# A change to a kernel

A Trainium2 kernel in raw Bass. Each change is traced through the code before it is run; then its result is given, and at the end why.

## The inputs

From the reference program:

~~~python
kernel_name = 'mk_xattn_ffn_d2_seqx_r8_2553f0'
~~~

The reference program's inputs, by name, type and shape:

~~~text
x: float32 [16, 64, 256]
ctx_512: float32 [16, 64, 64]
L0_ffn_router_w: float32 [8, 256]
L0_ffn_gate_w: float32 [8, 512, 256]
L0_ffn_up_w: float32 [8, 512, 256]
L0_ffn_down_w: float32 [8, 256, 512]
L1_xattn_Wq: float32 [2048, 256]
L1_xattn_w_kc_q: float32 [16, 128, 192]
L1_xattn_w_kc_kv: float32 [16, 128, 64]
L1_xattn_W_qr: float32 [16, 192, 64]
L1_xattn_W_kr: float32 [16, 64, 64]
L1_xattn_Wo: float32 [256, 2048]
L1_ffn_weight: float32 [256, 256]
L1_ffn_scale: float32 [256]
L1_ffn_expert_masks: float32 [32, 256, 256]
L1_ffn_router_w: float32 [32, 256]
~~~

## The kernel

This version passes the check below. Parts that the changes do not touch are left out, as marked.

~~~python
from contextlib import ExitStack
import numpy as np
import concourse.bass as bass
from concourse import mybir
F32, F32R, BF16, I16, I32, U32 = mybir.dt.float32, mybir.dt.float32r, mybir.dt.bfloat16, mybir.dt.int16, mybir.dt.int32, mybir.dt.uint32
ALU, ACT, AX = mybir.AluOpType, mybir.ActivationFunctionType, mybir.AxisListType
P = 128
NT = 8
H = 256
S = 64
NPAIR = 16
NKV = 8
# ... lines 13 to 24 left out
NE_D = 32
PACK = 8
B_BITS = 3
NPAIR_D = NE_D + NT - 1
# ... lines 29 to 40 left out
MASKS_EACH = 4
UNITS = [(0, 0), (0, 1), (2, 0), (2, 1), (1, 0), (1, 1)]
SBUF_BASE, SBUF_END = 16512, 229344
C_IOTA, C_ROW, C_TILE, C_KCOS, C_KSIN, C_QCOS = 0, 128, 129, 137, 201, 265
C_W = C_QCOS + 3 * 2 * S
# ... lines 46 to 76 left out
def build(nc, x, ctx_in, cst_in, sel_in, kv_in, router_w, ffn_w, fold_in,
          weight_t, scale, masks_t, router_dt, out):
    with ExitStack() as ctx:
        places = {}
        place = [SBUF_BASE]
        def sb(name, shape, dt=F32):
            n = int(np.prod(shape[1:])) * (2 if dt == BF16 else 4)
            at = place[0]
            place[0] = (at + n + 31) // 32 * 32
            places[name] = at
            return nc.alloc_sbuf_tensor_at(name, shape, dt, offset=at)
# ... lines 88 to 91 left out
        bank = [ctx.enter_context(nc.psum_tensor(f"bank{i}", [P, 512], F32)) for i in range(8)]
# ... lines 93 to 95 left out
        cst = sb("cst", [P, C_W])
# ... lines 97 to 104 left out
        ones = sb("ones", [P, P])
        ones_b = sb("ones_b", [P, P], BF16)
        before = sb("before", [P, P], BF16)
# ... lines 108 to 187 left out
        WE = sb("WE", [P, NE_D, 2 * H])
# ... lines 189 to 191 left out
        for u in range(NU):
            place[0] = places["WE"] + MASKS_EACH * FOLD_SLOT[u] * 4 * 2 * H
            end = place[0] + MASKS_EACH * 4 * 2 * H
            AW_hi.append(sb(f"AW_hi{u}", [P, 2, 2 * QD], F32R))
            AW_lo.append(sb(f"AW_lo{u}", [P, 2, 2 * QD], F32R))
            AW_full.append(over(f"AW_full{u}", f"AW_lo{u}", [P, 2, 2 * QD], F32))
            MW.append(sb(f"MW{u}", [P, 2, 2 * P]))
            assert place[0] <= end
        assert places["AW_hi1"] >= y_end
        folds = []
        for i, at in enumerate((b_place, places["xq32"], c_last + 4 * (F_W + R_W), c_last + 8 * (F_W + R_W), c_last,
                                b_place + 4 * (F_W + R_W), kvr_place)):
            place[0] = at
            folds.append(sb(f"fold{i}", [P, F_W + R_W]))
        assert places["fold3"] + 4 * (F_W + R_W) <= SBUF_END and places["fold1"] + 4 * (F_W + R_W) <= places["xg0"]
        assert places["fold6"] + 4 * (F_W + R_W) <= places["kvr2"]
        folds.append(folds[0])
        f_rot = [f[:, F_W:F_W + R_W] for f in folds]
        def fold_part(u, lo, n):
            return folds[u][:, lo:lo + 2 * n].rearrange("p (h n) -> p h n", h=2)
        f_wq, f_kcq, f_wo, f_kv = ([fold_part(u, lo, n) for u in range(NU)] for lo, n in ((0, H), (2 * H, QD), (2 * H + 2 * QD, H), (4 * H + 2 * QD, S)))
        place[0] = b_place
        roped = [sb(f"roped{i}", [P, 2, 512]) for i in range(4)]
        assert place[0] <= places["VW"]
        place[0] = kvr_place
        roped += [sb(f"roped{i}", [P, 2, 512]) for i in range(4, NUNIT)]
        assert place[0] <= places["kvr2"]
        place[0] = c_last
        w_raw = sb("w_raw", [P, 2, H])
        wT = sb("wT", [P, 2 * H])
        o_scale = sb("o_scale", [P, H])
        rdT = sb("rdT", [P, 2, NE_D])
        rd_c = sb("rd_c", [P, 2, NE_D])
        xT = [sb(f"xT{i}", [P, 2 * P]) for i in range(2)]
        pT_d = [sb(f"pT_d{i}", [P, 2 * P]) for i in range(2)]
        assert place[0] <= SBUF_END - 2 * 4 * NT * H
        place[0] = b_place
        pay = sb("pay", [P, NT, PAY])
        assert place[0] <= places["VW"]
        place[0] = places["VW"]
        dg = sb("dg", [P, NT, PAY])
        assert place[0] <= places["XNT_hi"]
        place[0] = places["XNT_hi"]
        acc = sb("acc", [P, NT, H])
        assert place[0] <= places["qrT"]
        place[0] = places["XN"]
        l_d = sb("l_d", [P, NT, NE_D])
# ... lines 239 to 247 stand in the diff
        slot_block = sb("slot_block", [P, NT], U32)
        first_e = sb("first_e", [P, NT])
        turns_at = sb("turns_at", [P, NT])
        row_id = sb("row_id", [P, NT])
        row_e = sb("row_e", [P, NT])
        pair_b = sb("pair_b", [P, 8 * NGROUP])
        packed = sb("packed", [P, 8 * NGROUP // PACK])
        pair_bi = sb("pair_bi", [P, 8 * NGROUP // PACK], U32)
        s_row = sb("s_row", [P, NT])
        s_rest = sb("s_rest", [P, 2, NT])
        s_parts = sb("s_parts", [P, 3, NT], BF16)
        s_sorted = sb("s_sorted", [P, NT])
        owner_d = sb("owner_d", [P, NT], U32)
        final_at = sb("final_at", [P, NT - 1], U32)
        less_top = sb("less_top", [P, NT])
        minus_half = sb("minus_half", [P, NT])
        l_sum = sb("l_sum", [P, NT])
        top_w = sb("top_w", [P, NT])
        l_exp = sb("l_exp", [P, NT, NE_D])
        assert place[0] <= places["XNT"]
        place[0] = places["qrT"]
        at_row_d = sb("at_row_d", [P, NT, P], BF16)
        of_block_d = sb("of_block_d", [P, 3, NT, NT], BF16)
        of_scale_d = sb("of_scale_d", [P, NT, 3, NT], BF16)
        at_pair = sb("at_pair", [P, 8 * NGROUP, NT - 1])
        row_w = sb("row_w", [P, NT, NE_D])
        assert place[0] <= places["probT"]
        place[0] = places["XNT"]
        dgT = sb("dgT", [P, NT, 2 * P])
        pT_d += xT
        assert place[0] <= SBUF_END
        x_tok = nc.dram_tensor("x_tok", (NT * P, PAY), F32).ap()
        x_rows = nc.dram_tensor("x_rows", (NT * P, XROW // 2), U32).ap()
        y_rows = nc.dram_tensor("y_rows", ((2 * NT + NBLK) * P, H), F32).ap()
        ctx_loaded, cst_loaded, out_stored = sem("ctx_loaded"), sem("cst_loaded"), sem("out_stored")
        rows_in = [sem(f"rows_in{i}") for i in range(NT // 2)]
        sel_loaded = sem("sel_loaded")
        consts_built, bconsts_built = sem("consts_built"), sem("bconsts_built")
        a_cleared, qn_ready, q_turned, qT_ready = sem("a_cleared"), sem("qn_ready"), sem("q_turned"), sem("qT_ready")
        nat_ready, nat_read = sem("nat_ready"), sem("nat_read")
        mx_ready, mx_turned, mxT_ready = sem("mx_ready"), sem("mx_turned"), sem("mxT_ready")
        scores_ready, probs_ready = sem("scores_ready"), sem("probs_ready")
        probs_turned, turned_read, table_loaded = sem("probs_turned"), sem("turned_read"), sem("table_loaded")
        pv_ready, pv_read, o_turned = sem("pv_ready"), sem("pv_read"), sem("o_turned")
        att_read, x1_ready = sem("att_read"), sem("x1_ready")
        dve_chain, pool_chain = sem("dve_chain"), sem("pool_chain")
# ... lines 294 to 323 left out
        l_ready, l_copied, hot_d_ready, counted_d = (sem(n) for n in ("l_ready", "l_copied", "hot_d_ready", "counted_d"))
        scales_ready, l_summed, centred, x_tok_stored = (sem(n) for n in ("scales_ready", "l_summed", "centred", "x_tok_stored"))
        pairs_ready, one_hots_ready, one_hots_summed, owner_d_ready = (
            sem(n) for n in ("pairs_ready", "one_hots_ready", "one_hots_summed", "owner_d_ready"))
# ... lines 328 to 331 left out
        dg_turned, dgT_ready, pT_ready, z_ready, z_added = (sem(n) for n in ("dg_turned", "dgT_ready", "pT_ready", "z_ready", "z_added"))
# ... lines 333 to 337 left out
        def inverse_root(dve, link, lo=0, hi=NT):
# ... lines 339 to 345 left out
        def positions(dve, link, R, start):
# ... lines 347 to 352 left out
            link(dve.tensor_scalar(blk, blk, MAGIC, MAGIC, ALU.add, ALU.subtract))
            link(dve.scalar_tensor_tensor(lo, blk, -float(P), pos, ALU.mult, ALU.add))
            link(dve.tensor_tensor(R.of_block[:, 0], blk[:, :, None].to_broadcast([P, n, R.n_blk]),
                                   cst[:, None, C_IOTA:C_IOTA + R.n_blk].to_broadcast([P, n, R.n_blk]), ALU.is_equal))
            for k in range(R.choices):
                c = slice(k * NT, (k + 1) * NT)
                dve.tensor_tensor(R.of_block[:, 1, c], R.of_block[:, 0, c],
                                  cst[:, C_TILE:C_TILE + NT, None].to_broadcast([P, NT, R.n_blk]), ALU.mult)
            dve.tensor_scalar(R.of_block[:, 2], R.of_block[:, 0], cst[:, C_ROW:C_ROW + 1], None, ALU.mult)
            for k in range(R.choices):
                c = slice(k * NT, (k + 1) * NT)
                dve.tensor_tensor(R.at_row[:, c], lo[:, c, None].to_broadcast([P, NT, P]),
                                  cst[:, None, C_IOTA:C_IOTA + P].to_broadcast([P, NT, P]), ALU.is_equal).then_inc(spots_ready, 1)
# ... lines 366 to 373 left out
        def count(pe, hot_of, n_e, B, done):
            hot = hot_of[:].rearrange("p t e -> p (t e)")
            n = NT * n_e
            for back in range(NT):
                pe.matmul(B[:, back * n_e:n], (ones_b if back else before)[:], hot[:, 0:n - back * n_e],
                          start=back == 0, stop=back == NT - 1, skip_group_check=True)
            for t in range(NT):
                mm = pe.matmul(B[:, n:n + n_e], ones_b[:], hot[:, t * n_e:(t + 1) * n_e],
                               start=t == 0, stop=t == NT - 1, skip_group_check=True)
# ... lines 383 to 396 left out
        def best(dve, link, R):
# ... lines 398 to 400 left out
            for t in range(NT):
                ins = dve.max_index(R.top_i[:, t, :], R.top[:, t, :], R.logits[:, t, :])
            link(ins)
        def mark(dve, link, R):
            link(dve.tensor_copy(R.top_f[:], R.top_i[:, :, 0:R.choices]))
            for k in range(R.choices):
                link(dve.tensor_tensor(R.hot[:, k], R.top_f[:, :, k:k + 1].to_broadcast([P, NT, R.n_e]),
                                       cst[:, None, C_IOTA:C_IOTA + R.n_e].to_broadcast([P, NT, R.n_e]), ALU.is_equal))
        @block.sync
        def _(sp):
# ... lines 411 to 426 left out
            sp.dma_start(cst[:], cst_in).then_inc(cst_loaded, 16)
# ... lines 428 to 467 left out
        def _(pool):
# ... lines 469 to 472 left out
            pool.memset(ones[:], 1.0).then_inc(consts_built, 1)
# ... lines 474 to 476 left out
            pool.memset(ones_b[:], 1.0).then_inc(bconsts_built, 1)
# ... lines 478 to 482 left out
            for dst, src in ((kvr2[:], ctx2), (kvr[:, :, 0, :], ctxn)):
                n = src.shape[1]
                r = rot[:, 0:n, :]
                cos = cst[:, None, C_KCOS:C_KCOS + S].to_broadcast([P, n, S])
                sin = cst[:, None, C_KSIN:C_KSIN + S].to_broadcast([P, n, S])
# ... lines 488 to 492 left out
            link(pool.tensor_scalar(spare[:], cst[:, C_IOTA:C_IOTA + NBLK], float(P), float(2 * NT * P), ALU.mult, ALU.add))
# ... lines 494 to 546 left out
        def _(pe):
# ... lines 548 to 561 left out
            def natural(t):
# ... lines 563 to 566 left out
                for kvhalf in range(2):
                    for bb in range(2):
                        for kvl in range(4):
                            mm = pe.matmul(bank[kvl][64 * bb:64 * bb + 64, kvhalf * 4 * S:(kvhalf + 1) * 4 * S],
                                           qT[t % 2][32 * kvl:32 * kvl + 32, kvhalf, bb * S:(bb + 1) * S],
                                           keys(t, kvl, bb, kvhalf), start=kvhalf == 0, stop=False, skip_group_check=True)
# ... lines 573 to 579 left out
            def total(e):
                pe.wait_ge(w_summed, e + 1)
                pe.wait_ge(mxT_ready, e + 1)
                pe.matmul(bank[7][:, 3 * P:3 * P + 3], ones[:], w_sum[e % 2][:], start=True, stop=True).then_inc(w_total, 1)
            def less_max(t):
                pe.wait_ge(mxT_ready, t + 1)
                pe.wait_ge(nat_read, 4 * t + 4)
                for kvl in range(4):
                    pe.matmul(bank[kvl][:], mxT[t % 2][:], negsel[:, kvl, :], start=False, stop=True,
                              skip_group_check=True).then_inc(scores_ready, 1)
# ... lines 590 to 814 left out
            def to_keys_outer(u, g):
# ... lines 816 to 819 left out
                for r in range(2):
                    for h, n, at in ((0, g, 0), (1, 2 + g, 192)):
                        pe.matmul(bank[2 + g][half(h, g) * S:(half(h, g) + 1) * S, :], MW[u][:, r, at:at + S], roped[n][:, r, :],
                                  start=r == 0, stop=False, skip_group_check=True)
            def to_keys_middle(u):
                pe.wait_ge(roped_ready, NUNIT * u + NUNIT + 2)
                pe.sem_inc(pe_waited, 1)
                for r in range(2):
                    for g in range(2):
                        for h in range(2):
                            at, to = h * S, half(h, g) * S
                            mm = pe.matmul(bank[2 + g][to:to + S, :], MW[u][at:at + S, r, S + at:2 * S + at], roped[4 + g][at:at + S, r, :],
                                           start=False, stop=r == 1, skip_group_check=True)
# ... lines 833 to 844 left out
                                       start=True, stop=True)
                mm.then_inc(s_ready, 1)
            def turn_probs(u):
                pe.wait_ge(prob_ready, 2 * u + 2)
                for t in range(NT):
                    if t % 4 == 0:
                        pe.wait_ge(ctxT_ready, 2 * u + t // 4 + 1)
                    mm = pe.transpose(bank[6 + t // 4][:, (t % 4) * P:(t % 4 + 1) * P], prob[:, t].rearrange("p h l -> p (h l)"), identf[:])
                    if t % 4 == 3:
                        mm.then_inc(prob_turned, 1)
            def contexts(u):
                pe.wait_ge(probT_ready, 2 * u + 2)
                pe.sem_inc(pe_waited, 1)
                for n in range(NT):
                    if n == NT // 2:
                        settle(mm, 2 * u + (3 if u < NU - 1 else 2))
                    lo, hi = (0, NT) if n < NT // 2 else (NT, 0)
                    for h, b in ((0, lo + 2 * (n % 4)), (1, hi + 2 * (n % 4)), (0, hi + 2 * (n % 4) + 1), (1, lo + 2 * (n % 4) + 1)):
                        at = place_of(h, b) * S
                        mm = pe.matmul(bank[6 + b // NT][h * S:(h + 1) * S, (b % NT) * S:(b % NT + 1) * S], kvr2[at:at + S, b, :],
                                       probT[at:at + S, b * S:(b + 1) * S], start=True, stop=True)
                mm.then_inc(c_ready, 1)
            pe.wait_ge(A_copied, 2 * (NU - 2))
            pe.wait_ge(V_done, NU)
            pe.wait_ge(M_copied, 2 * (NU - 2))
            pe.wait_ge(kvrT_ready, 2)
            for h in range(NT // 2):
                if h == 0:
                    pe.wait_ge(XN_ready, 2)
                if h == NT // 4:
                    pe.wait_ge(XN_acted, NT // 2)
                for k in range(2):
                    for t in range(2):
                        mm = pe.transpose(bank[h][:, (2 * k + t) * P:(2 * k + t + 1) * P],
                                          XN[:, 2 * h + t, k * P:(k + 1) * P], identf[:])
                mm.then_inc(rows_turned, 1)
            pe.wait_ge(XNT_split, NT // 4)
            def project_out(t, lo, hi):
                if t >= 4:
                    pe.wait_ge(x3_ready, t - 3)
                for u in range(lo, hi):
                    mm = pe.matmul(bank[t % 4][:, 0:H], ctxT[:, u, t * P:(t + 1) * P], VW[:, u, :], start=u == 0, stop=u == NU - 1)
                if hi == NU:
                    mm.then_inc(o_ready, 1)
            def count_d(t):
# ... lines 890 to 897 stand in the diff
                pe.wait_ge(x3_ready, t + 1)
                if t >= 2:
                    pe.wait_ge(xT_ready, t - 1)
                for k in range(2):
                    mm = pe.transpose(bank[4 + t % 2][:, k * P:(k + 1) * P], pay[:, t, H + k * P:H + (k + 1) * P], identf[:])
                mm.then_inc(x3_turned, 1)
            def route(t):
                pe.wait_ge(xT_ready, t + 1)
                pe.wait_ge(rd_ready, 1)
                if t >= 1:
                    pe.wait_ge(l_copied, t)
                for k in range(2):
                    mm = pe.matmul(bank[6][:, 0:NE_D], xT[t % 2][:, k * P:(k + 1) * P], rd_c[:, k, :], start=k == 0, stop=k == 1)
                mm.then_inc(l_ready, 1)
            project(0, 0)
            project(0, 1)
            for u in range(NU):
                project(u, 2)
                project(u, 3)
                project(u, 4)
                to_keys_outer(u, 0)
                project(u, 5)
                to_keys_outer(u, 1)
                to_keys_middle(u)
                if u + 1 < NU:
                    project(u + 1, 0)
                    project(u + 1, 1)
                else:
                    pe.wait_ge(ctxT_ready, 2 * NU - 2)
                    project_out(0, 0, NU - 2)
                if u:
                    turn_probs(u - 1)
                scores(u)
                if u:
                    contexts(u - 1)
            project_out(1, 0, NU - 2)
            project_out(2, 0, NU - 2)
            turn_probs(NU - 1)
            project_out(3, 0, NU - 2)
            contexts(NU - 1)
            pe.wait_ge(ctxT_ready, 2 * NU + 2)
            pe.wait_ge(d_loaded, 48)
            for k in range(2):
                mm = pe.matmul(bank[7][:, 0:NE_D], ones[:], rdT[:, k, :], start=k == 0, stop=k == 1)
            mm.then_inc(rd_summed, 1)
            for t in range(4):
                project_out(t, NU - 2, NU)
                if t >= 1:
                    turn_x3(t - 1)
                if t >= 2:
                    route(t - 2)
            for t in range(4, NT):
                project_out(t, 0, NU // 2)
                turn_x3(t - 1)
                if t == 4:
                    route(2)
                if t >= 5:
                    count_d(t - 5)
                if t >= 6:
                    count_d(t - 3)
                project_out(t, NU // 2, NU)
                route(t - 1)
            turn_x3(NT - 1)
            count_d(5)
# ... lines 962 to 969 stand in the diff
            mm.then_inc(one_hots_summed, 1)
            def turn_rows_d(b):
                pe.wait_ge(*rows_back(b))
                if b >= 2:
                    pe.wait_ge(dgT_ready, b - 1)
                for k in range(2):
# ... lines 976 to 982 stand in the diff
                mm.then_inc(one_hots_summed, 1)
            def blocks_of(i):
                return pe.value_load(pair_bi[0:1, bass.ds(i, 1)], min_val=0, max_val=(1 << B_BITS * PACK) - 1)
            pe.wait_ge(WE_ready, NE_D)
            pe.sem_inc(z_ready, 4)
            pe.wait_ge(pairs_ready, 1)
            words = [blocks_of(i) for i in range(3)]
            sort_scales()
            turn_rows_d(0)
            turn_rows_d(1)
            for j in range(NPAIR_D):
                i, r = divmod(j, PACK)
                b = (words[i] >> (B_BITS * r)) & (NT - 1)
                e = ((j + NE_D) - b) & (NE_D - 1)
                pe.wait_ge(pT_ready, j + 1)
                pe.wait_ge(z_added, j + 1)
                for k in range(2):
                    mm = pe.matmul(bank[4 + r % 4][:, 0:H], pT_d[r % 4][:, k * P:(k + 1) * P],
                                   WE_k[:, bass.ds(e, 1), k, :].rearrange("p a o -> p (a o)"), start=k == 0, stop=k == 1)
                mm.then_inc(z_ready, 1)
                if j + 2 < NT:
                    turn_rows_d(j + 2)
                if r == PACK // 2 and len(words) < NGROUP:
                    words.append(blocks_of(len(words)))
        @block.scalar
        def _(act):
            def queries(t):
                act.wait_ge(q_turned, t + 1)
                act.activation(qT[t % 2][:].rearrange("p k n -> p (k n)"), bank[7][:, 0:2 * P], ACT.Copy).then_inc(qT_ready, 1)
            def exp(t, kvl):
                act.wait_ge(scores_ready, 4 * t + kvl + 1)
                if t:
                    act.wait_ge(probs_turned, 4 * t - 3 + kvl)
                act.activation(pnat[kvl][:], bank[kvl][:], ACT.Exp).then_inc(probs_ready, 1)
            def unturn_probs(t, kvl):
                act.wait_ge(probs_turned, 4 * t + kvl + 1)
                if t:
                    act.wait_ge(pv_ready, 2 * t - 1 + kvl // 2)
                act.activation(pT[kvl][:], bank[4 + kvl % 2][:], ACT.Copy).then_inc(turned_read, 1)
            def magnitudes(e, m):
                if m == 0:
                    act.wait_ge(raw_loaded[e % 3], 16 * (e // 3) + 16)
                    if e >= 2:
                        act.wait_ge(w_total, e - 1)
# ... lines 1027 to 1029 left out
            def outputs(t):
# ... lines 1031 to 1033 left out
                act.activation(o_sb[:], bank[6][:], ACT.Copy).then_inc(pv_read, 1)
            def unturn_x1(h):
                act.wait_ge(rows_turned, h + 1)
                act.activation(XNT[:, :, 2 * h * P:2 * (h + 1) * P], bank[h][:].rearrange("p (k n) -> p k n", k=2),
                               ACT.Copy).then_inc(rowsT_ready, 1)
# ... lines 1039 to 1061 left out
            act.activation(rT[:].rearrange("p k e -> p (k e)"), bank[4][:, 0:2 * NE], ACT.Copy).then_inc(r_ready, 1)
            unturn_x1(3)
            act.wait_ge(kv_turned, 1)
            for h in range(2):
                act.activation(kvrT[:, h * 512:(h + 1) * 512], bank[h][:], ACT.Copy).then_inc(kvrT_ready, 1)
            act.wait_ge(logits_ready, NT // 2)
            act.activation(RB.logits[:].rearrange("p t e -> p (t e)"), bank[5][:, 0:NT * NE], ACT.Copy).then_inc(logits_copied, 1)
# ... lines 1069 to 1080 left out
            def rows(j, par, r):
                act.wait_ge(xg_turned, j + 1)
                act.activation(xgT[par][:], bank[0].bitcast(BF16)[:, 0:H], ACT.Copy).then_inc(xgT_ready, 1)
                if j == 0:
                    act.wait_ge(block_w_ready, 1)
                act.activation(hs[r][:, 0:1], xg[r][:, H:H + 2].bitcast(F32), ACT.Copy, scale=block_w[:, 0, bass.ds(j, 1)]).then_inc(rows_read, 1)
# ... lines 1087 to 1093 left out
            def outputs(j):
# ... lines 1095 to 1097 left out
                act.activation(y[j % 4][:], bank[6][:, 0:H], ACT.Copy, scale=hs[j % 4][:, 5:6]).then_inc(y_copied, 1)
# ... lines 1099 to 1116 left out
            def fold(u):
                banks = [bank[i] for i in FOLD_BANKS[u]]
                for c in range(2):
                    act.wait_ge(A_ready, 2 * u + c + 1)
                    act.activation(AW_hi[u][:, c, :], banks[c][:, 0:2 * QD], ACT.Copy).then_inc(A_done, 1)
                if u >= 2:
                    for c in range(2):
                        act.activation(AW_full[u][:, c, :], banks[c][:, 0:2 * QD], ACT.Copy).then_inc(A_copied, 1)
                act.wait_ge(M_ready, u + 1)
                act.activation(VW[:, u, :], banks[2][:, 0:H], ACT.Copy).then_inc(V_done, 1)
                if u >= 2:
                    for r, keys in enumerate((banks[3][:, 0:2 * P], banks[2][:, 2 * P:4 * P])):
                        act.activation(MW[u][:, r, :], keys, ACT.Copy).then_inc(M_copied, 1)
# ... lines 1130 to 1132 left out
            def queries(u):
                for g in range(2):
                    act.wait_ge(keyed, 2 * u + g + 3)
                    act.wait_ge(s_ready, u + 1)
                    act.activation(qrT[:, g * 512:(g + 1) * 512], bank[2 + g][:], ACT.Copy).then_inc(qrT_ready, 1)
            def probs(u):
                for g in range(2):
                    act.wait_ge(prob_turned, 2 * u + g + 1)
                    act.wait_ge(c_ready, u + 1)
                    act.activation(probT[:, g * 512:(g + 1) * 512], bank[6 + g][:], ACT.Copy).then_inc(probT_ready, 1)
            def contexts(u):
                act.wait_ge(c_ready, u + 2)
                for g in range(2):
                    act.activation(ctxT[:, u, g * 512:(g + 1) * 512], bank[6 + g][:], ACT.Copy).then_inc(ctxT_ready, 1)
# ... lines 1147 to 1151 left out
            act.wait_ge(scales_q_ready, 1)
            for t in range(NT // 2, NT):
                act.activation(XN[:, t, :], X[:, t, :], ACT.Identity, scale=rstd[:, t:t + 1], bias=less_mean_q[:, t:t + 1]).then_inc(XN_acted, 1)
            for h in range(NT // 2):
                act.wait_ge(rows_turned, NT // 2 + h + 1)
                act.activation(XNT_hi[:, :, 2 * h * P:2 * (h + 1) * P], bank[h][:].rearrange("p (k n) -> p k n", k=2),
                               ACT.Copy).then_inc(rowsT_ready, 1)
            for u in range(NU):
                queries(u)
                if u:
                    probs(u - 1)
                exp(u, 0)
                if u:
                    contexts(u - 1)
                exp(u, 1)
            probs(NU - 1)
            contexts(NU - 1)
            def copy_x3(t):
                act.wait_ge(x3_turned, t + 1)
                if t >= 2:
                    act.wait_ge(l_ready, t - 1)
                act.activation(xT[t % 2][:], bank[4 + t % 2][:, 0:2 * P], ACT.Copy).then_inc(xT_ready, 1)
            def copy_logits(t):
                act.wait_ge(l_ready, t + 1)
                act.activation(l_d[:, t, :], bank[6][:, 0:NE_D], ACT.Copy).then_inc(l_copied, 1)
            for t in range(4):
                copy_x3(t)
                if t >= 1:
                    copy_logits(t - 1)
            copy_logits(3)
            for t in range(4, NT):
                copy_x3(t)
                copy_logits(t)
            for batch, tiles in enumerate((range(FIRST_ROWS), range(FIRST_ROWS, NT))):
                act.wait_ge(scales_ready, batch + 1)
                for t in tiles:
                    act.activation(l_exp[:, t, :], l_d[:, t, :], ACT.Exp, scale=rstd[:, t:t + 1], bias=less_top[:, t:t + 1],
                                   accum_out=l_sum[:, t:t + 1]).then_inc(l_summed, 1)
            def rows_d(b):
                act.wait_ge(dg_turned, b + 1)
                act.activation(dgT[:, b, :], bank[b % 2][:, 0:2 * P], ACT.Copy).then_inc(dgT_ready, 1)
            def blocks_of(i):
                return act.value_load(pair_bi[0:1, bass.ds(i, 1)], min_val=0, max_val=(1 << B_BITS * PACK) - 1)
            act.wait_ge(pairs_ready, 1)
# ... lines 1196 to 1204 stand in the diff
                if r == PACK // 2 and len(words) < NGROUP:
                    words.append(blocks_of(len(words)))
        @block.vector
        def _(dve):
            link = Chain(dve, dve_chain)
            dve.memset(less_magic[:], -MAGIC)
            dve.memset(magic[:], MAGIC).then_inc(magic_set, 1)
            dve.memset(bank[6][:], 0.0).then_inc(a_cleared, 1)
            def statistics(tiles):
                for t in tiles:
                    ins = dve.bn_stats(stats[:, t, :], X[:, t, :])
                link(ins)
            def aggregate():
                for t in range(NT):
                    ins = dve.bn_aggr(mv[:, t, :], stats[:, t, :])
                link(ins)
                link(dve.tensor_scalar(var[:], mv[:, :, 1], EPS, None, ALU.add))
                inverse_root(dve, link)
            def query_scale(lo, hi):
                for t in range(lo, hi):
                    ins = dve.bn_aggr(mv[:, t, :], stats[:, t, :])
                link(ins)
                link(dve.tensor_scalar(var[:, lo:hi], mv[:, lo:hi, 1], EPS, None, ALU.add))
                inverse_root(dve, link, lo, hi)
                link(dve.tensor_scalar(rstd_q[:, lo:hi], rstd[:, lo:hi], Q_SCALE, None, ALU.mult))
            def queries(t):
                if t >= 2:
                    dve.wait_ge(q_turned, t - 1)
                dve.tensor_scalar(qn[t % 2][:], X[:, t, :], mv[:, t, 0:1], rstd_q[:, t:t + 1], ALU.subtract,
                                  ALU.mult).then_inc(qn_ready, 1)
            def maxima(t, kvl):
                dve.wait_ge(nat_ready, 4 * t + kvl + 1)
                dve.tensor_reduce(mx[:, kvl, :], bank[kvl][:].rearrange("p (h s) -> p h s", s=S), AX.X, ALU.max).then_inc(nat_read, 1)
            def split_max(t):
                dve.wait_ge(nat_read, 4 * t + 4)
                if t:
                    dve.wait_ge(mx_turned, t)
                m = mx[:].rearrange("p a h -> p (a h)")
                link(dve.tensor_copy(mx_parts[:, 0, :], m))
                link(dve.tensor_tensor(mx_rest[:], m, mx_parts[:, 0, :], ALU.subtract))
                link(dve.tensor_copy(mx_parts[:, 1, :], mx_rest[:]))
                dve.tensor_tensor(mx_parts[:, 2, :], mx_rest[:], mx_parts[:, 1, :], ALU.subtract).then_inc(mx_ready, 1)
            def unturn_max(t):
                dve.wait_ge(mx_turned, t + 1)
# ... lines 1249 to 1284 left out
            for t in range(NT):
# ... lines 1286 to 1304 left out
                if t == NT - 2:
# ... lines 1306 to 1308 left out
                    dve.tensor_scalar(r_raw[:], r_raw[:], r_mv[:, 0:1], None, ALU.subtract).then_inc(r_centred, 1)
            add_att(NT - 1)
            def normalise():
                aggregate()
                dve.sem_inc(roots_ready, 1)
                for t in range(NT // 2):
                    ins = dve.tensor_scalar(XN[:, t, :], X[:, t, :], mv[:, t, 0:1], rstd[:, t:t + 1], ALU.subtract, ALU.mult)
# ... lines 1316 to 1332 left out
            link(dve.tensor_tensor(gate[:, 0, :], RB.top[:, :, 1], RB.top[:, :, 0], ALU.subtract))
# ... lines 1334 to 1342 left out
            link(dve.tensor_scalar(n_blocks, n_blocks, MAGIC, MAGIC, ALU.add, ALU.subtract))
            link(dve.tensor_tensor_scan(upto, ones[:, 0:NE], n_blocks, 0.0, ALU.mult, ALU.add))
            link(dve.tensor_tensor(start, upto, n_blocks, ALU.subtract))
            positions(dve, link, RB, start)
            link(dve.tensor_tensor(below[:], upto[:, None, :].to_broadcast([P, NBLK, NE]),
                                   cst[:, C_IOTA:C_IOTA + NBLK, None].to_broadcast([P, NBLK, NE]), ALU.is_le))
# ... lines 1349 to 1352 left out
            link(dve.tensor_tensor(below[:], block_e[:, :, None].to_broadcast([P, NBLK, NE]),
                                   cst[:, None, C_IOTA:C_IOTA + NE].to_broadcast([P, NBLK, NE]), ALU.is_equal))
# ... lines 1355 to 1367 left out
            dve.tensor_scalar(slot_f[:, 0, :], bank[7][:, 0:NBLK], 0.0, cst[:, C_ROW:C_ROW + 1], ALU.is_ge, ALU.mult)
# ... lines 1369 to 1400 left out
            def fold(u):
                banks = [bank[i] for i in FOLD_BANKS[u]]
                for c in range(2):
                    dve.wait_ge(A_done, 2 * u + c + 1)
                    dve.tensor_tensor(AW_lo[u][:, c, :], banks[c][:, 0:2 * QD], AW_hi[u][:, c, :].bitcast(F32),
                                      ALU.subtract).then_inc(A_split, 1)
# ... lines 1407 to 1410 left out
            def split_rest(u):
                dve.wait_ge(A_copied, 2 * (u - 2) + 2)
                dve.tensor_tensor(AW_lo[u][:], AW_full[u][:], AW_hi[u][:].bitcast(F32), ALU.subtract).then_inc(A_less, 1)
            def rope(u, n):
# ... lines 1415 to 1418 left out
                for r in range(2):
                    at = C_QCOS + (2 * c + r) * S
                    ins = dve.tensor_tensor(roped[n][:, r, :].rearrange("p (b s) -> p b s", s=S), src,
                                            cst[:, None, at:at + S].to_broadcast([P, 8, S]), ALU.mult)
                ins.then_inc(roped_ready, 1)
            def less_max(u, h):
# ... lines 1425 to 1429 left out
                dve.tensor_tensor(prob[:, :, h, :], src, s_stat[:, h, 0, :, None].to_broadcast([P, NT, S]), ALU.subtract).then_inc(s_less, 1)
# ... lines 1431 to 1440 left out
                dve.scalar_tensor_tensor(X[:, t, :], yg[:, t, 1, :], gate[:, 1, t:t + 1], X[:, t, :],
                                         ALU.mult, ALU.add).then_inc(x2_ready, 1)
                dve.wait_ge(x2_ready, t + 1)
                link(dve.bn_stats(stats[:, t, :], X[:, t, :]))
            aggregate()
            dve.scalar_tensor_tensor(less_mean_q[:], mv[:, :, 0], -1.0, rstd[:], ALU.mult, ALU.mult).then_inc(scales_q_ready, 1)
            dve.wait_ge(M_ready, 4)
            for t in range(NT // 2):
                ins = dve.tensor_scalar(XN[:, t, :], X[:, t, :], mv[:, t, 0:1], rstd[:, t:t + 1], ALU.subtract, ALU.mult)
            ins.then_inc(XN_ready, 1)
            for h in range(NT // 2):
                dve.wait_ge(rowsT_ready, NT // 2 + h + 1)
                dve.tensor_tensor(XNT_lo[:, :, 2 * h * P:2 * (h + 1) * P], bank[h][:].rearrange("p (k n) -> p k n", k=2),
                                  XNT_hi[:, :, 2 * h * P:2 * (h + 1) * P].bitcast(F32), ALU.subtract).then_inc(XNT_split, 1)
            def ternary():
                dve.wait_ge(d_loaded, 48)
                link(dve.tensor_scalar(w_raw[:], w_raw[:], 2.0, MAGIC, ALU.mult, ALU.add))
                link(dve.tensor_scalar(w_raw[:], w_raw[:], MAGIC, 1.0, ALU.subtract, ALU.min))
                link(dve.tensor_scalar(w_raw[:], w_raw[:], -1.0, None, ALU.max))
                dve.tensor_tensor(wT[:].rearrange("p (k o) -> p k o", k=2), w_raw[:], o_scale[:, None, :].to_broadcast([P, 2, H]),
                                  ALU.mult).then_inc(wT_ready, 1)
            rope(0, 0)
            rope(0, 1)
            for u in range(NU):
                for n in (2, 3, 4):
                    rope(u, n)
                if u:
                    by_sum(u - 1, 0)
                rope(u, 5)
                if u:
                    by_sum(u - 1, 1)
                else:
                    ternary()
                if u + 1 < NU:
                    rope(u + 1, 0)
                    rope(u + 1, 1)
                if u + 2 < NU:
                    split_rest(u + 2)
                for h in range(2):
                    less_max(u, h)
            for h in range(2):
                by_sum(NU - 1, h)
            dve.tensor_scalar(row_id[:], cst[:, C_TILE:C_TILE + NT], cst[:, C_ROW:C_ROW + 1], None, ALU.add)
            dve.wait_ge(rd_summed, 1)
            dve.scalar_tensor_tensor(rd_c[:], bank[7][:, None, 0:NE_D].to_broadcast([P, 2, NE_D]), -1.0 / H, rdT[:],
# ... lines 1486 to 1493 stand in the diff
                dve.tensor_scalar(var[:, lo:hi], mv[:, lo:hi, 1], EPS, None, ALU.add).then_inc(var_ready, 1)
            def scales(batch, lo, hi):
                dve.wait_ge(root_ready, batch + 1)
                dve.scalar_tensor_tensor(less_top[:, lo:hi], top_d[:, lo:hi, 0], -1.0, rstd[:, lo:hi], ALU.mult, ALU.mult).then_inc(scales_ready, 1)
            def centre(lo, hi):
                for t in range(lo, hi):
                    ins = dve.bn_aggr(mv[:, t, :], stats[:, t, :])
                link(ins)
                for t in range(lo, hi):
                    dve.tensor_scalar(pay[:, t, 0:H], pay[:, t, H:2 * H], mv[:, t, 0:1], None, ALU.subtract).then_inc(centred, 1)
            for t in range(NT):
                dve.wait_ge(o_ready, t + 1)
                dve.tensor_tensor(pay[:, t, H:2 * H], X[:, t, :], bank[t % 4][:, 0:H], ALU.add).then_inc(x3_ready, 1)
                if t in (2, 3, 4):
                    best_d(t - 2)
                if t >= 4:
                    best_d(t - 1)
                dve.wait_ge(x3_ready, t + 1)
                link(dve.bn_stats(stats[:, t, :], pay[:, t, H:2 * H]))
                if t == 4:
                    centre(0, 2)
                if t == 5:
                    centre(2, FIRST_ROWS)
                    variances(0, FIRST_ROWS)
                if t == 6:
                    scales(0, 0, FIRST_ROWS)
                    centre(FIRST_ROWS, 7)
                if t == 7:
                    centre(7, NT)
# ... lines 1523 to 1535 stand in the diff
            link(dve.tensor_scalar(slot_block[:], slot_u[:], 7, None, ALU.logical_shift_right))
            of_block, of_tile, of_token = (of_block_d[:, i] for i in range(3))
            link(dve.tensor_tensor(of_block, slot_block[:, :, None].to_broadcast([P, NT, NT]),
# ... lines 1539 to 1547 stand in the diff
            dve.wait_ge(one_hots_summed, 1)
            dve.tensor_copy(owner_d[:], bank[2][:, 0:NT]).then_inc(owner_d_ready, 1)
            link(dve.tensor_tensor(turns_at[:], first_e[:], cst[:, C_IOTA:C_IOTA + NT], ALU.add))
            link(dve.tensor_scalar(final_at[:], turns_at[:, 1:NT], 4.0, None, ALU.add))
            n = 8 * NGROUP
            link(dve.tensor_tensor(at_pair[:], cst[:, C_IOTA:C_IOTA + n, None].to_broadcast([P, n, NT - 1]),
                                   turns_at[:, None, 1:NT].to_broadcast([P, n, NT - 1]), ALU.is_ge))
            link(dve.tensor_reduce(pair_b[:], at_pair[:], AX.X, ALU.add))
            of = pair_b[:].rearrange("p (g r) -> p g r", r=PACK)
            total = of[:, :, 0]
            for r in range(1, PACK):
                into = packed[:] if r < PACK - 1 else pair_bi[:]
                link(dve.scalar_tensor_tensor(into, of[:, :, r], float(1 << B_BITS * r), total, ALU.mult, ALU.add))
                total = into
            dve.sem_inc(pairs_ready, 1)
            dve.sem_inc(z_added, 4)
            dve.wait_ge(l_summed, NT)
            link(dve.reciprocal(top_w[:], l_sum[:]))
            link(dve.tensor_tensor(s_row[:], rstd[:], top_w[:], ALU.mult))
            hi, mid, lo = (s_parts[:, i, :] for i in range(3))
            link(dve.tensor_copy(hi, s_row[:]))
            link(dve.tensor_tensor(s_rest[:, 0], s_row[:], hi, ALU.subtract))
            link(dve.tensor_copy(mid, s_rest[:, 0]))
            link(dve.tensor_tensor(lo, s_rest[:, 0], mid, ALU.subtract))
            dve.tensor_tensor(of_scale_d[:], of_block[:, :, None, :].to_broadcast([P, NT, 3, NT]),
                              s_parts[:].rearrange("p k t -> p t k")[:, :, :, None].to_broadcast([P, NT, 3, NT]), ALU.mult).then_inc(one_hots_ready, 1)
            link(dve.tensor_tensor(base_d[:], ends, row_id[:, :, None].to_broadcast([P, NT, NE_D]), ALU.is_le))
            link(dve.tensor_reduce(row_e[:], base_d[:], AX.X, ALU.add))
            link(dve.tensor_tensor(row_w[:], row_e[:, :, None].to_broadcast([P, NT, NE_D]),
                                   cst[:, None, C_IOTA:C_IOTA + NE_D].to_broadcast([P, NT, NE_D]), ALU.is_equal))
            row_w_flat = row_w[:].rearrange("p b e -> p (b e)")
            def blocks_of(i):
                return dve.value_load(pair_bi[0:1, bass.ds(i, 1)], min_val=0, max_val=(1 << B_BITS * PACK) - 1)
            words = [blocks_of(0)]
            dve.wait_ge(one_hots_summed, 2)
            link(dve.tensor_reduce(s_sorted[:], bank[3][:, 0:3 * NT].rearrange("p (k b) -> p b k", k=3), AX.X, ALU.add))
            link(dve.tensor_tensor(row_w[:], row_w[:], s_sorted[:, :, None].to_broadcast([P, NT, NE_D]), ALU.mult))
            dve.wait_ge(acc_cleared, 1)
            for j in range(NPAIR_D):
                i, r = divmod(j, PACK)
                if j < NT:
                    dve.wait_ge(*rows_back(j))
                b = (words[i] >> (B_BITS * r)) & (NT - 1)
                at = acc[:, bass.ds(b, 1), :] if r % 2 else dg[:, bass.ds(b, 1), H:2 * H]
                at = at.rearrange("p a o -> p (a o)")
                weight = row_w_flat[:, bass.ds(b * (NE_D - 1) + j, 1)]
                dve.wait_ge(z_ready, j + 5)
# ... lines 1595 to 1598 left out
def constants():
    c = np.zeros((P, C_W), np.float32)
    p = np.arange(P)
    c[:, C_IOTA:C_IOTA + P] = np.arange(P)
# ... lines 1603 to 1624 left out
    return np.repeat(one, S, axis=1).view(np.float32)
# ... lines 1626 to 1654 left out
    both = np.stack([qr, qr[:, :, :, ::-1]], axis=1).reshape(NU, P, 2 * QD)
    keys = np.asarray(w_kr).reshape(NU, P, S).transpose(0, 2, 1)
    return np.concatenate([both, np.concatenate([keys, keys], axis=1)], axis=2)
LAYOUTS = {
# ... lines 1659 to 1661 left out
    "L1_ffn_weight": (P, 2 * H), "L1_ffn_scale": (P, H), "L1_ffn_expert_masks": (NE_D, P, 2 * H), "L1_ffn_router_w": (P, 2 * NE_D),
# ... lines 1663 to 1684 left out
~~~

## The check

Each version is built for the chip and then run in the instruction-level simulator with its race detector on. The run must end, and the outputs must be finite and agree with the reference within bounds. A version can fail by a data race, a semaphore race, a deadlock, NaN or inf, wrong values, a read of memory that it has not written, or a refusal by the build. The simulator fills memory that was never written with NaN and refuses most reads of bytes that still belong to an earlier tile.

## Change 1, to the kernel above

~~~diff
--- before.py
+++ after.py
@@ -239,9 +239,10 @@
         top_d = sb("top_d", [P, NT, 8])
         top_i_d = sb("top_i_d", [P, NT, 8], U32)
         hot_d = sb("hot_d", [P, NT, NE_D], BF16)
+        below_d = sb("below_d", [P, NT, NE_D], BF16)
         base_d = sb("base_d", [P, NT, NE_D])
         picked_d = sb("picked_d", [P, NT, NE_D])
-        counts_d = sb("counts_d", [P, 2, NE_D])
+        counts_d = sb("counts_d", [P, NE_D])
         slot_d = sb("slot_d", [P, NT])
         slot_u = sb("slot_u", [P, NT], U32)
         slot_lo = sb("slot_lo", [P, NT], U32)
@@ -890,8 +891,10 @@
                 pe.wait_ge(hot_d_ready, t + 1)
                 n = (NT - t) * NE_D
                 pe.matmul(bank[7][:, t * NE_D:(t + 1) * NE_D], before[:], hot_d[:, t, :], start=t == 0, stop=True, skip_group_check=True)
-                mm = pe.matmul(bank[7][:, (t + 1) * NE_D:(NT + 1) * NE_D], ones_b[:],
-                               hot_d[:, t:t + 1, :].to_broadcast([P, NT - t, NE_D]), start=t == 0, stop=True, skip_group_check=True)
+                pe.matmul(bank[7][:, (t + 1) * NE_D:(NT + 1) * NE_D], ones_b[:],
+                               hot_d[:, t:t + 1, :].to_broadcast([P, NT - t, NE_D]), start=False, stop=True, skip_group_check=True)
+                mm = pe.matmul(bank[7][:, 0:NT * NE_D], ones_b[:], below_d[:, t:t + 1, :].to_broadcast([P, NT, NE_D]),
+                               start=False, stop=True, skip_group_check=True)
                 if t == NT - 1:
                     mm.then_inc(counted_d, 1)
             def turn_x3(t):
@@ -962,8 +965,9 @@
             count_d(6)
             route(NT - 1)
             count_d(7)
-            pe.wait_ge(one_hots_ready, 1)
             for t in range(NT):
+                if t % 4 == 0:
+                    pe.wait_ge(one_hots_ready, t // 4 + 1)
                 for part in (1, 2):
                     mm = pe.matmul(bank[2][:, 0:NT], at_row_d[:, t, :], of_block_d[:, part, t, :],
                                    start=t == 0 and part == 1, stop=t == NT - 1 and part == 2)
@@ -976,7 +980,7 @@
                     mm = pe.transpose(bank[b % 2][:, k * P:(k + 1) * P], dg[:, b, k * P:(k + 1) * P], identf[:])
                 mm.then_inc(dg_turned, 1)
             def sort_scales():
-                pe.wait_ge(one_hots_ready, 2)
+                pe.wait_ge(one_hots_ready, 3)
                 for t in range(NT):
                     mm = pe.matmul(bank[3][:, 0:3 * NT], at_row_d[:, t, :], of_scale_d[:, t].rearrange("p k b -> p (k b)"),
                                    start=t == 0, stop=t == NT - 1)
@@ -1196,9 +1200,15 @@
             words = [blocks_of(i) for i in range(2)]
             for j in range(NPAIR_D):
                 i, r = divmod(j, PACK)
+                if j == 0:
+                    act.wait_ge(dg_turned, 1)
+                    act.wait_ge(z_ready, 1)
+                    act.activation(pT_d[0][:], bank[0][:, 0:2 * P], ACT.Copy).then_inc(pT_ready, 1)
                 if j < NT:
                     rows_d(j)
                     act.wait_ge(dgT_ready, j + 1)
+                if j == 0:
+                    continue
                 b = (words[i] >> (B_BITS * r)) & (NT - 1)
                 act.wait_ge(z_ready, j + 1)
                 act.activation(pT_d[r % 4][:], dgT[:, bass.ds(b, 1), :].rearrange("p a n -> p (a n)"), ACT.Copy).then_inc(pT_ready, 1)
@@ -1486,8 +1496,10 @@
                                      ALU.mult, ALU.add).then_inc(rd_ready, 1)
             def best_d(t):
                 dve.wait_ge(l_copied, t + 1)
-                link(dve.max(top_d[:, t, :], l_d[:, t, :]))
-                link(dve.max_index(top_i_d[:, t, :], top_d[:, t, :], l_d[:, t, :]))
+                l = l_d[:, t, :]
+                link(dve.max(top_d[:, t, :], l))
+                link(dve.max_index(top_i_d[:, t, :], top_d[:, t, :], l))
+                dve.tensor_tensor(below_d[:, t, :], top_i_d[:, t, 0:1].to_broadcast([P, NE_D]), cst[:, C_IOTA:C_IOTA + NE_D], ALU.is_lt)
                 dve.tensor_tensor(hot_d[:, t, :], top_i_d[:, t, 0:1].to_broadcast([P, NE_D]), cst[:, C_IOTA:C_IOTA + NE_D],
                                   ALU.is_equal).then_inc(hot_d_ready, 1)
             def variances(lo, hi):
@@ -1523,13 +1535,7 @@
                     variances(FIRST_ROWS, NT)
             best_d(NT - 1)
             dve.wait_ge(counted_d, 1)
-            end, start = (counts_d[:, i, :] for i in range(2))
-            n_tok = bank[7][:, NT * NE_D:(NT + 1) * NE_D]
-            link(dve.tensor_tensor_scan(end, ones[:, 0:NE_D], n_tok, 0.0, ALU.mult, ALU.add))
-            link(dve.tensor_tensor(start, end, n_tok, ALU.subtract))
-            link(dve.tensor_tensor(base_d[:], bank[7][:, 0:NT * NE_D].rearrange("p (t e) -> p t e", e=NE_D),
-                                   start[:, None, :].to_broadcast([P, NT, NE_D]), ALU.add))
-            link(dve.tensor_tensor(picked_d[:], hot_d[:], base_d[:], ALU.mult))
+            link(dve.tensor_tensor(picked_d[:], hot_d[:], bank[7][:, 0:NT * NE_D].rearrange("p (t e) -> p t e", e=NE_D), ALU.mult))
             link(dve.tensor_reduce(slot_d[:], picked_d[:], AX.X, ALU.add))
             link(dve.tensor_copy(slot_u[:], slot_d[:]))
             dve.tensor_scalar(slot_lo[:], slot_u[:], P - 1, None, ALU.bitwise_and)
@@ -1539,9 +1545,12 @@
                                    cst[:, None, C_IOTA:C_IOTA + NT].to_broadcast([P, NT, NT]), ALU.is_equal))
             dve.tensor_tensor(of_tile, of_block, cst[:, C_TILE:C_TILE + NT, None].to_broadcast([P, NT, NT]), ALU.mult)
             dve.tensor_scalar(of_token, of_block, cst[:, C_ROW:C_ROW + 1], None, ALU.mult)
-            dve.tensor_tensor(at_row_d[:], slot_lo[:, :, None].to_broadcast([P, NT, P]),
-                              cst[:, None, C_IOTA:C_IOTA + P].to_broadcast([P, NT, P]), ALU.is_equal).then_inc(one_hots_ready, 1)
+            for t in (0, 4):
+                dve.tensor_tensor(at_row_d[:, t:t + 4], slot_lo[:, t:t + 4, None].to_broadcast([P, 4, P]),
+                                  cst[:, None, C_IOTA:C_IOTA + P].to_broadcast([P, 4, P]), ALU.is_equal).then_inc(one_hots_ready, 1)
             scales(1, FIRST_ROWS, NT)
+            end = counts_d[:]
+            link(dve.tensor_tensor_scan(end, ones[:, 0:NE_D], bank[7][:, NT * NE_D:(NT + 1) * NE_D], 0.0, ALU.mult, ALU.add))
             ends = end[:, None, :].to_broadcast([P, NT, NE_D])
             link(dve.tensor_tensor(picked_d[:], ends, cst[:, C_TILE:C_TILE + NT, None].to_broadcast([P, NT, NE_D]), ALU.is_le))
             link(dve.tensor_reduce(first_e[:], picked_d[:], AX.X, ALU.add))
~~~

### Trace

1. Hunks in order.
- Allocation: new `below_d` ([P, 8, 32] BF16, 512 bytes); `counts_d` shrinks from [P, 2, 32] to [P, 32], so later tiles in the old XN region move.
- `count_d`: the ones matmul at t=0 loses its start; a third matmul adds `below_d[:, t]` to bank 7 columns 0:256.
- PE one-hot loop: waits `one_hots_ready` 1 at t=0 and 2 at t=4; `sort_scales` waits 3.
- ACT: pair 0 copies bank 0 straight to `pT_d[0]`, then `rows_d(0)`, then `continue`.
- DVE `best_d`: writes `below_d` before `hot_d`.
- DVE slots: `picked_d` reads bank 7 directly; `base_d` and `start` leave this place.
- DVE: `at_row_d` in two halves, and the scan for `end` moved after `scales(1, ...)`.

2. Space. From `places["XN"]`: l_d 1024, top_d 256, top_i_d 256, hot_d 512, below_d 512, base_d 1024, picked_d 1024, counts_d 128 make 4736. Eight small tiles from slot_d to row_e add 256: 4992. With 39 pairs packed by 8, NGROUP is taken as 5: pair_b 160, packed 32, pair_bi 32 give 5216. s_row 32, s_rest 64, s_parts 64, s_sorted 32, owner_d 32, final_at 32 give 5472. Four more of 32 give 5600, and l_exp 1024 gives 6624. XN is indexed as 8 tiles of 256 columns and transposed against `identf`; in F32 it is 8192 bytes. The definition of XN is left out, but the assert against `places["XNT"]` has about 1.5 KiB to spare if XNT follows XN. The move stays inside dead XN bytes: its last readers are the transposes counted by `rows_turned`, and DVE has passed `rowsT_ready` for all four of them.

3. Written bits in `count_d`, t=0. `before` goes to columns 0:32 with start=True; the Trainium skill's PSUM page says this clears the bits of the whole 2 KiB bank and sets those of the written columns. The ones matmul on 32:288, start=False, finds bits clear and overwrites. The below matmul on 0:256 finds all bits set and adds. Would the old start=True have hurt? Yes: it would clear the bits of 0:32 and the third matmul would then overwrite tile 0's ranks. The diff changes it to `start=False`, which closes this.

4. Later trips. The PE order is count_d(0); then 1 and 3; then 2 and 4; then 5, 6, 7. Count 3 before 2 only adds, so order does not matter after 0. At t=3, `before` adds to 96:128, ones to 128:288, below to 0:256. At t=7, `before` adds to 224:256, ones to 256:288, below to 0:256. All target columns were written at t=0. Widths are at most 288 columns, within one bank. The earlier `rd_summed` matmul used bank 7 columns 0:32; its DVE reader `rd_c` precedes the first `hot_d` in DVE order, and count_d(0) waits `hot_d_ready` 1.

5. Is the value the same? The old slot was rank within expert plus `start[e]`, the number of tokens with expert below e. `below_d` is `top_i_d < iota`, so its entry e is 1 for a token whose expert is less than e. Summed over 128 rows and eight tiles, this is exactly start[e], broadcast to each of the eight tile groups. Column group t also holds previous tiles' totals and earlier rows' hits. The sums are at most 1024 and exact in FP32. Group 8, columns 256:288, receives only ones matmuls, so the totals for `end` are not polluted.

6. Who writes `below_d` before PE reads it? It is issued after the linked `max_index`, and `hot_d` after it carries `hot_d_ready`. Could `hot_d_ready` come before `below_d` has landed? VectorE is a strict FIFO queue in the PSUM page, and the skill's VectorE page has the next operation start only after the pipe empties. That DRAIN is explicitly not a visibility fence for an immediate same-engine reader. Here the reader is PE, gated by completion of a later DVE write. `of_tile` and `of_token` in this kernel are ordered for PE in the same way through `at_row_d`. Operands are U32 and F32 in SBUF, with BF16 output, as in the neighbouring `hot_d` operation.

7. `picked_d` reads hot_d from SBUF and one input from PSUM, which is legal. `counted_d` is now on the third matmul of count_d(7); matmuls complete in order, so all sums are in. `route(NT - 1)` precedes count_d(7) and writes bank 6. No PE writer is on bank 7 during this read: afterwards PE fills bank 2.

8. The moved scan. Does anything overwrite bank 7 columns 256:288 before the scan? PE next writes bank 2, then waits `pairs_ready` before banks 3, 0 and 1 and the z matmuls, of which j=3 is the first on bank 7. DVE increments `pairs_ready` after the linked scan. Ordered. `base_d` is next written by the later `is_le`, so the removed write is not missed. `end` is linked before `picked_d` uses `ends`, and the old picked_d reader, the slot_d reduce, was linked.

9. Semaphore counts. The halves of `at_row_d` give `one_hots_ready` 1 and 2, and `of_scale_d` gives 3. PE reads tiles 0 to 3 after 1, and 4 to 7 after 2; parts 1 and 2 of `of_block_d` precede both halves on DVE. `slot_lo` is followed by linked slot_block and of_block, so the halves read settled bytes. `sort_scales` needs 3; DVE reaches it through `one_hots_summed` 1 and `l_summed` 8. ACT produces the latter before waiting for `pairs_ready`. No cycle appears.

10. ACT pair 0. Is b always 0? `turns_at[b] = first_e[b] + b` is at least 1 for b in 1 to 7, so `0 >= turns_at` is false seven times and pair_b[0] is 0. Bank 0 holds tile 0 after `dg_turned` 1. The copy therefore equals dgT[:, 0].

11. Waits around it. `z_ready` 1 is met by `sem_inc(z_ready, 4)`, which PE issues before the turns. PE overwrites bank 0 in turn_rows_d(2), after z matmul 0, which waited `pT_ready` 1, and after `dgT_ready` 1 from the second ACT read. Both reads are closed. turn_rows_d(1) uses bank 1 while ACT reads bank 0. `continue` skips only the ordinary copy and the r == 4 word load, untouched at r=0. At j=1, pT_ready becomes 2; at j=4, z_ready 5 means z matmul 0 is done before pT_d[0] is refilled; j=38 uses r=6 and slot 2 as before.

12. The riskiest new access is the below matmul accumulating on columns 0:32. It closes on `start=False` in the ones matmul. The riskiest early release is PE's first half, closed by DVE order before `one_hots_ready`. What remains is the hidden XN layout and any unseen waiter on `one_hots_ready`. The forecast is that the version runs to the end with matching values.

Verdict before the run: it passes the check (chance of passing: 91 in 100).

### Result

The version passed the check. It also gave the right result on a Trainium2 chip.

## Why change 1 passed

A near version failed with a data race:

~~~text
PsumBankConflict: PSUM bank conflict (core 0): Activation READ(bank6) and the earlier DVE READ(bank6) both use PSUM bank 6, partitions 0-31, and nothing orders them: the earlier instruction is DVE instruction #787 and engine Activation is only synchronized with DVE instructions through #782.
Prior Instruction I-8112 : DVE Max wait:S[l_ready]>=8 out=[dt.float32@top_d_230_set+56:[[64, 128], [1, 8]]] in=[dt.float32@bank6_set:[[512, 128], [1, 32]]]  update:S[dve_chain]++1
[cut]
~~~

From that version to this one:

~~~diff
--- before.py
+++ after.py
@@ -892,6 +892,6 @@
                 n = (NT - t) * NE_D
                 pe.matmul(bank[7][:, t * NE_D:(t + 1) * NE_D], before[:], hot_d[:, t, :], start=t == 0, stop=True, skip_group_check=True)
-                mm = pe.matmul(bank[7][:, (t + 1) * NE_D:(NT + 1) * NE_D], ones_b[:],
-                               hot_d[:, t:t + 1, :].to_broadcast([P, NT - t, NE_D]), start=t == 0, stop=True, skip_group_check=True)
+                pe.matmul(bank[7][:, (t + 1) * NE_D:(NT + 1) * NE_D], ones_b[:],
+                               hot_d[:, t:t + 1, :].to_broadcast([P, NT - t, NE_D]), start=False, stop=True, skip_group_check=True)
                 mm = pe.matmul(bank[7][:, 0:NT * NE_D], ones_b[:], below_d[:, t:t + 1, :].to_broadcast([P, NT, NE_D]),
                                start=False, stop=True, skip_group_check=True)
@@ -1496,10 +1496,6 @@
                                      ALU.mult, ALU.add).then_inc(rd_ready, 1)
             def best_d(t):
-                if t < NT - 1:
-                    dve.wait_ge(l_copied, t + 1)
-                    l = l_d[:, t, :]
-                else:
-                    dve.wait_ge(l_ready, NT)
-                    l = bank[6][:, 0:NE_D]
+                dve.wait_ge(l_copied, t + 1)
+                l = l_d[:, t, :]
                 link(dve.max(top_d[:, t, :], l))
                 link(dve.max_index(top_i_d[:, t, :], top_d[:, t, :], l))
~~~

The most easily broken place in the last `best_d` is who reads bank 6. `route(NT - 1)` fills it and increments `l_ready`. ACT's `copy_logits` then reads it into `l_d` and increments `l_copied`. Here DVE waits `dve.wait_ge(l_copied, t + 1)` and takes `l = l_d[:, t, :]`, so only ACT reads the bank and DVE works from SBUF.

The near version had, for the last tile, `dve.wait_ge(l_ready, NT)` and `l = bank[6][:, 0:NE_D]`. The message shows this: DVE Max waiting `S[l_ready]>=8`, reading bank6, with Activation synchronized only through DVE #782 while the Max is #787. The unnamed Activation read is likely `copy_logits(7)`, released by the same `l_ready`. Two engines reading one bank and quadrant unordered is a conflict; the message applies that rule, and the Trainium skill's PSUM page says a ScalarE read with a VectorE read also raises the collision on trn2.

The other close place is `start=False` on the ones matmul. By the PSUM page, a start there at t = 0 clears the written bits of the whole bank, so the below matmul would overwrite columns 0:32 and lose tile 0's ranks. The near version still had it, but its run stopped at the race; that effect alone was not run.

The trace in hindsight. The forecast was right. Steps 3 to 5 decided the values: bits cleared once at t = 0, then every sum added. No step examined which memory the last `best_d` reads, the place where the near version broke; step 7 only noted that `route(NT - 1)` writes bank 6.

Step 6 is false in "start only after the pipe empties": the VectorE page adds that a next operation that is not held starts earlier. Its other ground, completion of a later DVE write in the strict FIFO, remains.

The other numbers recount correctly, 6624 bytes and columns 0:288 included. Step 2 took NGROUP as 5 and guessed the XN layout; the accepted build settles the fit. The doubt about an unseen `one_hots_ready` waiter produced no fault in the run.

To carry over. When a change lets VectorE work on a matmul result that ScalarE also copies out, check which of them reads the PSUM bank and whether a semaphore orders the two, even when both only read. When an accumulating matmul is added to a shared bank, check that no start clears the written bits between the writes it must add onto and that matmul.
